# A change to a kernel

A Trainium2 kernel in raw Bass. Each change is traced through the code before it is run; then its result is given, and at the end why.

## The inputs

The reference program's inputs, by name, type and shape:

~~~text
L0_attn_x: float32 [4, 2048, 256]
L0_attn_norm_w: float32 [256]
L0_attn_norm_b: float32 [256]
L0_attn_in_proj_w: float32 [1024, 256]
L0_attn_conv_w_f: float32 [512, 1, 4]
L0_attn_conv_b_f: float32 [512]
L0_attn_x_proj_w_f: float32 [48, 512]
L0_attn_dt_proj_w_f: float32 [512, 16]
L0_attn_dt_proj_b_f: float32 [512]
L0_attn_A_log_f: float32 [512, 16]
L0_attn_D_f: float32 [512]
L0_attn_conv_w_r: float32 [512, 1, 4]
L0_attn_conv_b_r: float32 [512]
L0_attn_x_proj_w_r: float32 [48, 512]
L0_attn_dt_proj_w_r: float32 [512, 16]
L0_attn_dt_proj_b_r: float32 [512]
L0_attn_A_log_r: float32 [512, 16]
L0_attn_D_r: float32 [512]
L0_attn_out_proj_w: float32 [256, 512]
L0_ffn_attn_norm_w: float32 [256]
L0_ffn_ffn_norm_w: float32 [256]
L0_ffn_wq: float32 [256, 256]
L0_ffn_wk: float32 [64, 256]
L0_ffn_wv: float32 [64, 256]
L0_ffn_wo: float32 [256, 256]
L0_ffn_gate_w: float32 [8, 256]
L0_ffn_expert_w: float32 [8, 256, 256]
~~~

## The kernel

This version passes the check below. Parts that the changes do not touch are left out, as marked.

~~~python
import concourse.bass as bass
from concourse import mybir
from contextlib import ExitStack
F32 = mybir.dt.float32
BF16 = mybir.dt.bfloat16
ALU = mybir.AluOpType
ACT = mybir.ActivationFunctionType
AX = mybir.AxisListType
P = 128
C = 256
CK = C // P
CH = 512
# ... lines 13 to 17 left out
DI, DS, DTR = 512, 16, 16
DM = DI // P
TAPS = 4
HALO = TAPS - 1
WIN = CH + 2 * HALO
UNITS = DM * DS
class Phase:
# ... lines 25 to 28 left out
    def sb(self, name, shape, dtype=F32):
        return self.ctx.enter_context(self.nc.sbuf_tensor(f"{self.tag}_{name}", shape, dtype))
    def sem(self, name):
        self.sems.append(self.nc.alloc_semaphore(f"{self.tag}_{name}"))
        return self.sems[-1]
# ... lines 34 to 44 left out
def hold(eng, sem, value, passed):
    eng.wait_ge(sem, value)
    eng.sem_inc(passed, 1)
def rows(ap, i):
    return ap[bass.ds(i * CH, CH), :].rearrange("(t p) c -> p t c", p=P)
def cols(ap, i):
    return ap[:, bass.ds(i * CH, CH)].rearrange("(m p) t -> p m t", p=P)
def make_constants(nc, ident):
    with Phase(nc, "const") as ph:
        made = ph.sem("made")
# ... lines 55 to 63 left out
    NC = S // CH
# ... lines 65 to 67 left out
        sb, sem = ph.sb, ph.sem
        xs = sb("xs", [P, TT, C])
        tn = sb("tn", [P, TT, C])
        an = sb("an", [P, TT, C])
# ... lines 72 to 88 left out
        dve_passed, sp_passed = sem("dve_passed"), sem("sp_passed")
        t_ready, t_stored, a_ready = sem("t_ready"), sem("t_stored"), sem("a_ready")
        aT_ps, aT_sb, q_ps, k_ps, v_ps = sem("aT_ps"), sem("aT_sb"), sem("q_ps"), sem("k_ps"), sem("v_ps")
        high, rest, mid, low, v_ready = sem("high"), sem("rest"), sem("mid"), sem("low"), sem("v_ready")
        stored = sem("stored")
# ... lines 94 to 151 left out
                def split(i):
                    dve.wait_ge(q_ps, i + 1)
                    dve.wait_ge(high, 2 * i + 1)
                    nc.vector.tensor_tensor(qr[:, :, :], psum[:, 2:4, :], q3[:, 0, :, :], ALU.subtract).then_inc(rest, 1)
                    dve.wait_ge(high, 2 * i + 2)
                    nc.vector.tensor_tensor(kr[:, :], psum[0:KW, 4, :], k3[:, 0, :], ALU.subtract).then_inc(rest, 1)
                    dve.wait_ge(stored, STORES * i)
                    dve.wait_ge(mid, 2 * i + 1)
                    nc.vector.tensor_tensor(q3[:, 2, :, :], qr[:, :, :], q3[:, 1, :, :], ALU.subtract).then_inc(low, 1)
                    dve.wait_ge(mid, 2 * i + 2)
                    nc.vector.tensor_tensor(k3[:, 2, :], kr[:, :], k3[:, 1, :], ALU.subtract).then_inc(low, 1)
# ... lines 163 to 229 left out
def attention(nc, tag, psum, ident, qp, kp, v_in, ao, B, S):
    NT_Q = S // P
    NQB = S // CH
    N = B * KVH
    MROWS = REP * NT_Q
    NBUF = 3
# ... lines 236 to 244 left out
    NP = len(pieces)
    PB = 4
# ... lines 247 to 258 left out
    before = [0]
# ... lines 260 to 277 left out
    place = {use: n for n, use in enumerate(uses)}
# ... lines 279 to 292 left out
    with Phase(nc, tag) as ph:
        sb, sem = ph.sb, ph.sem
# ... lines 295 to 297 left out
        E = sb("e", [P, PB, REP, CH])
        O = sb("o", [P, CH])
        on = sb("on", [P, TT, REP, HD])
# ... lines 301 to 307 left out
        made, loaded = sem("made"), [sem(f"loaded{p}") for p in range(NBUF)]
        m_ps, m_red, n_max, mT_ps = sem("m_ps"), sem("m_red"), sem("n_max"), sem("mT_ps")
        m_high, m_rest, m_mid, m_low, m_in = sem("m_high"), sem("m_rest"), sem("m_mid"), sem("m_low"), sem("m_in")
        sp_passed, pool_passed, pe_passed = sem("sp_passed"), sem("pool_passed"), sem("pe_passed")
        s_ps, e_ready, masked, pv = sem("s_ps"), sem("e_ready"), sem("masked"), sem("pv")
        o_sb, oT_ps, recip, normed, stored = sem("o_sb"), sem("oT_ps"), sem("recip"), sem("normed"), sem("stored")
        BANK_O = 4
# ... lines 315 to 324 left out
                def load(it, par):
                    q, k, v = Q[par], K[par], V[par]
                    row = 0
                    for n in (3, 2, 1):
                        src = qp[bass.ds(it * REP, REP), 0:n, :, :]
                        sp.dma_start(q[row:row + n * HD, :, :], src.rearrange("h p d t -> (p d) h t")).then_inc(loaded[par], 16)
                        for r in range(n):
                            sp.dma_start(k[row + r * HD:row + (r + 1) * HD, :],
                                         kp[bass.ds(it, 1), 3 - n, :, :].rearrange("o d t -> (o d) t")).then_inc(loaded[par], 16)
                        row += n * HD
                    sp.dma_start(v[:, :, 0:HD], v_in[bass.ds(it, 1), :, :].rearrange("o (n p) d -> p (o n) d", p=P)
                                 ).then_inc(loaded[par], 16)
# ... lines 337 to 340 left out
                def store(it, qb):
                    b, g = it // KVH, it % KVH
                    sp.wait_ge(normed, it * NQB + qb + 1)
                    sp.dma_start(ao[bass.ds(b * S + qb * CH, CH), bass.ds(g * REP * HD, REP * HD)]
                                 .rearrange("(t p) c -> p t c", p=P),
                                 on[:, :, :, :].rearrange("p t h d -> p t (h d)")).then_inc(stored, 16)
# ... lines 347 to 547 left out
                def split(it):
                    dve.wait_ge(m_high, it + 1)
                    nc.vector.tensor_tensor(mr[:, :], psum[0:MROWS, turn_bank(("max", 0)), 0:P], m3[:, 0, :], ALU.subtract).then_inc(m_rest, 1)
                    dve.wait_ge(m_mid, it + 1)
                    nc.vector.tensor_tensor(m3[:, 2, :], mr[:, :], m3[:, 1, :], ALU.subtract).then_inc(m_low, 1)
# ... lines 553 to 581 left out
def ffn_out(nc, tag, psum, ident, ao, t_in, x, x_out, w_norm, woT, gateT, expT, n_chunks):
    NP = NE // 2
    GATE = 13
    ADDED0 = 6
    with Phase(nc, tag) as ph:
        sb, sem = ph.sb, ph.sem
# ... lines 588 to 598 left out
        lg, ex, sel = (sb(n, [P, TT, NE]) for n in ("lg", "ex", "sel"))
# ... lines 600 to 609 left out
        w_in, ones, masks, sp_passed = sem("w_in"), sem("ones"), sem("masks"), sem("sp_passed")
# ... lines 611 to 615 left out
        e_ps, added, r_ready, stored = sem("e_ps"), sem("added"), sem("r_ready"), sem("stored")
        BANK_A, BANK_O, BANK_L, BANKS_E = 0, 2, 2, (4, 5, 6, 7)
# ... lines 618 to 627 left out
                def load(i, par, first=False):
                    if not first:
                        hold(sp, aT_ps, i, sp_passed)
                        hold(sp, h_ready, 2 * i, sp_passed)
                    sp.dma_start(aos[:, :, :], rows(ao, i)).then_inc(at_in, 16)
                    sp.dma_start(ts[:, :, :], rows(t_in, i)).then_inc(at_in, 16)
                    if not first:
                        sp.wait_ge(r_ready, TT * (i - 1))
                    sp.dma_start(xs[par][:, :, :], rows(x, i)).then_inc(x_in[par], 16)
# ... lines 637 to 817 left out
def mamba_in(nc, tag, psum, ident, x, base, xp, zs, w_norm, b_norm, inT, B, S):
    NC = S // CH
    n_chunks = B * NC
    with Phase(nc, tag) as ph:
        sb, sem = ph.sb, ph.sem
        xs = sb("xs", [P, TT, C])
        sn = sb("sn", [P, TT, C])
        an = sb("an", [P, TT, C])
        bs = sb("bs", [P, TT, C])
# ... lines 827 to 836 left out
        dve_passed, sp_passed = sem("dve_passed"), sem("sp_passed")
        s_ready, a_ready, b_ready, b_stored = sem("s_ready"), sem("a_ready"), sem("b_ready"), sem("b_stored")
        aT_ps, aT_sb, x_ps, z_ps = sem("aT_ps"), sem("aT_sb"), sem("x_ps"), sem("z_ps")
        x_ready, z_ready, stored, zeroed = sem("x_ready"), sem("z_ready"), sem("stored"), sem("zeroed")
        with nc.Block() as block:
# ... lines 842 to 867 left out
            def _(dve):
                nc.vector.memset(zero[:, :, :], 0.0).then_inc(zeroed, 1)
                def norm(i):
# ... lines 871 to 891 left out
                    for t in range(TT):
                        dve.wait_ge(s_ready, TT * i + t + 1)
                        nc.vector.tensor_scalar(an[:, t, :], sn[:, t, :], rs[:, 1, t:t + 1], None,
                                                ALU.mult).then_inc(a_ready, 1)
                    dve.wait_ge(b_stored, 16 * i)
                    nc.vector.tensor_tensor(bs[:, :, :], xs[:, :, :], sn[:, :, :], ALU.add).then_inc(b_ready, 1)
                norm(0)
                def chunk(i, last):
                    if not last:
                        norm(i + 1)
                    dve.wait_ge(stored, 32 * i)
# ... lines 903 to 907 left out
            def _(pe):
                pe.wait_ge(w_in, 48)
                def chunk(i, last):
                    pe.wait_ge(aT_sb, CK * i)
                    for t in range(TT):
                        pe.wait_ge(a_ready, TT * i + t + 1)
                        for k in range(CK):
                            ins = nc.tensor.transpose(psum[:, k, t * P:(t + 1) * P], an[:, t, k * P:(k + 1) * P],
                                                      ident[:, :])
                    ins.then_inc(aT_ps, 1)
                    pe.wait_ge(aT_sb, CK * (i + 1))
                    for m in range(DM):
                        for half, bank, read, made in ((0, 2, x_ready, x_ps), (1, 4, z_ready, z_ps)):
                            if not (isinstance(i, int) and i == 0 and m < 2):
# ... lines 922 to 926 left out
                            ins.then_inc(made, 1)
# ... lines 928 to 934 left out
            def _(act):
# ... lines 936 to 940 left out
                def chunk(i, last):
                    act.wait_ge(aT_ps, i + 1)
                    act.wait_ge(z_ps, DM * i)
                    for k in range(CK):
                        nc.scalar.activation(aT[:, k, :], psum[:, k, :], ACT.Identity, scale=wn[:, k:k + 1],
                                             bias=bn[:, k:k + 1]).then_inc(aT_sb, 1)
                    if not last:
                        root(i + 1)
                    act.wait_ge(stored, 32 * i)
                    for m in range(DM):
                        act.wait_ge(z_ps, DM * i + m + 1)
                        nc.scalar.activation(zo[:, m, :], psum[:, 4 + m % 2, :], ACT.Silu).then_inc(z_ready, 1)
                root(0)
                looped(act, n_chunks, chunk)
def mamba_scan(nc, tag, psum, ident, reverse, xp, zs, y_other, y_out, conv_w, conv_b, xprojT, dtT, dt_b, a_log, d_w, B, S):
# ... lines 956 to 979 stand in the diff
        u = [sb(f"u{p}", [P, DM, CH]) for p in range(2)]
        dt = [sb(f"dt{p}", [P, DM, CH]) for p in range(2)]
        du = [sb(f"du{p}", [P, DM, CH]) for p in range(2)]
# ... lines 983 to 996 stand in the diff
        if reverse:
            yi = sb("yi", [P, DM, CH])
        cw, cb, tb, dw = sb("cw", [P, DM, TAPS]), sb("cb", [P, DM]), sb("tb", [P, DM]), sb("dw", [P, DM])
        cwd = sb("cwd", [P, DM, TAPS, P])
        dwd = sb("dwd", [P, DM, P])
# ... lines 1002 to 1022 stand in the diff
            if B > 1:
# ... lines 1024 to 1029 stand in the diff
                def load(i):
                    at = place(i)
                    sp.dma_start(win[:, :, :], xp[:, bass.ds(at // NC, 1), bass.ds((at % NC) * CH, WIN)]
                                 .rearrange("(m p) o t -> p m (o t)", p=P)).then_inc(win_in, 16)
# ... lines 1034 to 1062 stand in the diff
            def _(pool):
# ... lines 1064 to 1092 stand in the diff
            def _(pe):
# ... lines 1094 to 1182 stand in the diff
            def _(act):
                act.wait_ge(w_in, 112)
# ... lines 1185 to 1235 stand in the diff
                split(0, 0)
                middle(0, 0)
                for m in range(DM):
# ... lines 1239 to 1302 stand in the diff
                        ins = nc.vector.tensor_scalar(cwd[:, m, j, :], ident[:, :], cw[:, m, j:j + 1], None, ALU.mult)
                ins.then_inc(diags, 1)
                for m in range(DM):
                    ins = nc.vector.tensor_scalar(dwd[:, m, :], ident[:, :], dw[:, m:m + 1], None, ALU.mult)
# ... lines 1307 to 1370 stand in the diff
        ys = [sb(f"ys{p}", [P, DM, CH]) for p in range(2)]
        bs = [sb(f"bs{p}", [P, TT, C]) for p in range(2)]
        res = sb("res", [P, TT, C])
        wo = sb("wo", [P, DM, C])
        w_in, loaded = sem("w_in"), [sem("loaded_even"), sem("loaded_odd")]
        o_ps, added, stored = sem("o_ps"), sem("added"), sem("stored")
# ... lines 1377 to 1380 left out
        with nc.Block() as block:
            @block.sync
            def _(sp):
                def load(i, par, at):
                    sp.dma_start(ys[par][:, :, :], cols(y_in, at)).then_inc(loaded[par], 16)
                    sp.dma_start(bs[par][:, :, :], rows(base, at)).then_inc(loaded[par], 16)
                load(0, 0, 0)
                load(1, 1, 1)
                sp.dma_start(wo[:, :, :], outT.rearrange("(m p) n -> p m n", p=P)).then_inc(w_in, 16)
                def step(i, par):
                    sp.wait_ge(added, 2 * (i + 1))
                    sp.dma_start(rows(x_out, i), res[:, :, :]).then_inc(stored, 16)
                    load(i + 2, par, (i + 2) % n_chunks)
                phase_steps(sp, step)
                sp.wait_ge(stored, 16 * n_chunks)
# ... lines 1396 to 1411 left out
            def _(dve):
                def step(i, par):
                    dve.wait_ge(stored, 16 * i)
                    dve.wait_ge(loaded[par], 32 * (i // 2 + 1))
                    for n in range(2):
                        dve.wait_ge(o_ps, 2 * i + n + 1)
                        nc.vector.tensor_tensor(res[:, 2 * n:2 * n + 2, :],
                                                psum[:, 2 * par + n, :].rearrange("p (t c) -> p t c", t=2),
                                                bs[par][:, 2 * n:2 * n + 2, :], ALU.add).then_inc(added, 1)
                phase_steps(dve, step)
def macaron_block(nc, x, out, f, m, B, S):
    NT, N = B * S, B * S // CH
    scratch = lambda name, shape, dtype=F32: nc.dram_tensor(name, shape, dtype, kind="Internal").ap()
# ... lines 1425 to 1430 left out
    base = scratch("base", (NT, C))
    xp = scratch("xp", (DI, B, S + 2 * HALO))
    zs, y, yz = (scratch(n, (DI, NT)) for n in ("zs", "y", "yz"))
    with ExitStack() as ctx:
        psum = ctx.enter_context(nc.psum_tensor("psum", [P, 8, CH], F32))
        ident = ctx.enter_context(nc.sbuf_tensor("ident", [P, P], F32))
# ... lines 1437 to 1443 left out
        for tag, reverse, other, to in (("f", False, None, y), ("r", True, y, yz)):
# ... lines 1445 to 1448 left out
def kernel(**inputs):
# ... lines 1450 to 1453 left out
    B, S, _ = a["L0_attn_x"].shape
# ... lines 1455 to 1457 left out
    data = {"x": np.ascontiguousarray(a["L0_attn_x"].reshape(B * S, C))}
# ... lines 1459 to 1472 left out
    for part, arrays in (("", data), ("f_", ffn), ("m_", mamba)):
        aps[part] = {k: nc.dram_tensor(f"in_{part}{k}", w.shape, mybir.dt.from_np(w.dtype), kind="ExternalInput").ap()
# ... lines 1475 to 1480 left out
~~~

## The check

Each version is built for the chip and then run in the instruction-level simulator with its race detector on. The run must end, and the outputs must be finite and agree with the reference within bounds. A version can fail by a data race, a semaphore race, a deadlock, NaN or inf, wrong values, a read of memory that it has not written, or a refusal by the build. The simulator fills memory that was never written with NaN and refuses most reads of bytes that still belong to an earlier tile. The race detector takes semaphore waits and drains, with what follows from them, as order. Queue order serves between TensorE's matmuls and transposes, except in the row-tile case below; on another engine it does not order a compute instruction's write after an earlier compute instruction's read, whatever the distance. It also counts as data races, when nothing orders them, two engines on one PSUM bank and 32-partition quadrant, reads included; two matmuls from different row tiles of one tiling mode into one bank and quadrant; and two Pool instructions in which different Q7 cores both read or both write the same 16 partitions, the cores being counted from each operand's start partition. A wait on an engine's compute instruction covers its earlier compute instructions. Most reads of SBUF or PSUM bytes last written under another tensor's name are refused, padding included.

## Change 1, to the kernel above

~~~diff
--- before.py
+++ after.py
@@ -956,24 +956,24 @@
     NC = S // CH
     N = B * NC
     BC = 2 * DS
-    SEG = CH + 1
-    NH, CB = 4, 4
-    POOL_N = ()
-    assert NC % 2 == 0 and DS % NH == DS % CB == 0 and len(POOL_N) % 2 == 0 and all(n >= 3 for n in POOL_N)
+    UNIT = [(n, m) for n in range(DS) for m in range(DM)]
+    NH, NCS = 4, 8
+    POOL_N = (3, 6, 9, 12, 15)
     DVE_N = [n for n in range(DS) if n not in POOL_N]
-    data = slice(0, CH) if reverse else slice(1, SEG)
-    SEED = CH if reverse else 0
-    LAST = 0 if reverse else CH
+    assert NC % 2 == 0 and DS % NH == DS % NCS == 0 and all(n >= 3 for n in POOL_N)
+    LAST = 0 if reverse else CH - 1
     flip = slice(None, None, -1) if reverse else slice(None)
-    X0 = 4
-    row_bank = lambda n: 6 + n % 2
-    TAP_SLOTS, S_SILU, S_X, S_DT, S_EXP, S_DU = 7, 8, 9, 10, 12, 13
-    tap_slot = [z * TAP_SLOTS // (TAPS * DM) for z in range(TAPS * DM)]
-    def db_place(n):
-        return 2 if n in POOL_N else DVE_N.index(n) % 2
+    BANK_A, BANK_B, BANK_X = 4, 6, 7
+    PE_DT, PE_CONV, PE_X = 2, 7, 14
+    A_SPLIT, A_MID, A_SOFT, A_EXP, A_LN, A_CONV, A_SILU = 0, 1, 4, 9, 10, 9, 13
+    V_REST, V_LOW = 0, 1
+    G_ADD, G_DU = 10, 11
     def b_count(i, n):
         made = POOL_N if n in POOL_N else DVE_N
         return len(made) * i + sum(z <= n for z in made)
+    def b_turn(par, n):
+        made = POOL_N if n in POOL_N else DVE_N
+        return (par * (len(made) % 2) + made.index(n)) % 2
     with Phase(nc, tag) as ph:
         sb, sem = ph.sb, ph.sem
         win = sb("win", [P, DM, WIN])
@@ -983,14 +983,13 @@
         sp1 = sb("sp1", [P, DM, CH])
         bc = [sb(f"bc{p}", [3 * BC, CH], BF16) for p in range(2)]
         mid0 = sb("mid0", [BC, CH], BF16)
-        rest = sb("rest", [BC, CH])
         xd = sb("xd", [BC + DTR, CH])
-        sel = sb("sel", [3 * BC, BC, P], BF16)
-        db = [sb(f"db{p}", [P, DM, SEG]) for p in range(3 if POOL_N else 2)]
-        dec = [sb(f"dec{p}", [P, DM, SEG]) for p in range(2)]
-        h = [sb(f"h{p}", [P, DM, SEG]) for p in range(NH)]
-        cs = sb("cs", [P, CB, CH])
-        bs = sb("bs", [P, CH]) if POOL_N else None
+        sel = sb("sel", [3 * BC, DS, P], BF16)
+        db = [sb(f"db{p}", [P, DM, CH]) for p in range(2)]
+        dbp = sb("dbp", [P, DM, CH])
+        h = [sb(f"h{p}", [P, DM, CH]) for p in range(NH)]
+        cs = sb("cs", [P, NCS, CH])
+        bs = [sb(f"bs{p}", [P, CH]) for p in range(2)]
         state = sb("state", [P, DS, DM])
         zeros = sb("zeros", [P, DM])
         yo = sb("yo", [P, DM, CH])
@@ -1002,21 +1001,21 @@
         al, an = sb("al", [P, DM, DS]), sb("an", [P, DM, DS])
         wx = sb("wx", [P, DM, BC + DTR])
         wt = sb("wt", [BC + DTR, DI])
+        bcd = [nc.dram_tensor(f"{tag}_bcd{p}", (BC, CH), F32, kind="Internal").ap() for p in range(2)]
         sp_passed = sem("sp_passed")
         w_in, made, a_exp, a_neg, diags = sem("w_in"), sem("made"), sem("a_exp"), sem("a_neg"), sem("diags")
         cleared, win_in, cv_ps, cv_sb, u_ready = sem("cleared"), sem("win_in"), sem("cv_ps"), sem("cv_sb"), sem("u_ready")
         xp_ps, xd_sb, bc_high, bc_rest, bc_mid, bc_low = (sem(n) for n in ("xp_ps", "xd_sb", "bc_high", "bc_rest", "bc_mid", "bc_low"))
-        mid0_sb = sem("mid0_sb")
+        bc_out, c_in, b_in = sem("bc_out"), [sem(f"c_in{n}") for n in range(NCS)], [sem("b_in_even"), sem("b_in_odd")]
         dt_ps, dt_read, logs, dt_ready, du_ready = sem("dt_ps"), sem("dt_read"), sem("logs"), sem("dt_ready"), sem("du_ready")
-        b_ps, c_ps, b_sb, c_sb, decay = sem("b_ps"), sem("c_ps"), sem("b_sb"), sem("c_sb"), sem("decay")
-        dve_b, pool_b, seeded = sem("dve_b"), sem("pool_b"), sem("seeded")
+        b_ps, decay = sem("b_ps"), sem("decay")
+        dve_b, pool_b = sem("dve_b"), sem("pool_b")
         scanned, carried, hc_ready, summed = sem("scanned"), sem("carried"), sem("hc_ready"), sem("summed")
         y_done, y_read, stored = sem("y_done"), sem("y_read"), sem("stored")
         y_in, z_in, y_added = sem("y_in"), sem("z_in"), sem("y_added")
-        CLEARED = 2 + 2
-        HC0 = CB
+        NP = len(POOL_N)
         def place(i):
-            return (2 * N - 1 - i) % N if reverse else i % N
+            return (4 * N - 1 - i) % N if reverse else i % N
         def in_steps(eng, step):
             for r in range(NC):
                 step(r, r % 2, r == 0, r == 0, r == NC - 1)
@@ -1024,6 +1023,8 @@
                 with eng.Fori(0, B - 1) as b:
                     for r in range(NC):
                         step(b * NC + NC + r, r % 2, False, r == 0, r == NC - 1)
+        def chunk_of(i, par, n):
+            return (i, par, n) if n < DS else (i + 1, 1 - par, n - DS)
         with nc.Block() as block:
             @block.sync
             def _(sp):
@@ -1034,29 +1035,59 @@
                 def store(i):
                     hold(sp, y_read, DM * (i + 1), sp_passed)
                     sp.dma_start(cols(y_out, place(i)), yo[:, :, :]).then_inc(stored, 16)
-                def load_z(i):
-                    sp.dma_start(yo[:, :, :], cols(zs, place(i))).then_inc(z_in, 16)
+                def store_bc(i, par):
+                    hold(sp, xd_sb, i + 1, sp_passed)
+                    sp.dma_start(bcd[par], xd[0:BC, :]).then_inc(bc_out, 16)
+                def row_c(i, par, n):
+                    if n == 0:
+                        hold(sp, bc_out, 16 * (i + 1), sp_passed)
+                    sp.dma_start(cs[:, n % NCS, :], bcd[par][DS + n:DS + n + 1, :].to_broadcast([P, CH])).then_inc(c_in[n % NCS], 16)
+                def row_b(i, par, j):
+                    sp.dma_start(bs[(par * (NP % 2) + j) % 2][:, :], bcd[par][POOL_N[j]:POOL_N[j] + 1, :].to_broadcast([P, CH])
+                                 ).then_inc(b_in[(par * (NP % 2) + j) % 2], 16)
                 load(0)
                 for dst, src in ((cw[:, :, :], conv_w), (cb[:, :], conv_b), (tb[:, :], dt_b), (dw[:, :], d_w), (al[:, :, :], a_log),
                                  (wx[:, :, :], xprojT.rearrange("(m p) n -> p m n", p=P)), (wt[BC:BC + DTR, :], dtT)):
                     sp.dma_start(dst, src).then_inc(w_in, 16)
                 if reverse:
                     sp.dma_start(yi[:, :, :], cols(y_other, place(0))).then_inc(y_in, 16)
+                sp.wait_ge(cv_ps, DM)
+                load(1)
+                store_bc(0, 0)
+                for n in range(NCS):
+                    row_c(0, 0, n)
+                for j in range(2):
+                    row_b(0, 0, j)
                 def step(i, par, first, opens, ends):
-                    hold(sp, cv_ps, DM * (i + 1), sp_passed)
-                    load(i + 1)
-                    if not first:
-                        store(i - 1)
-                    if reverse:
-                        if not first:
-                            hold(sp, stored, 16 * i, sp_passed)
-                        load_z(i)
-                        hold(sp, y_added, DM * (i + 1), sp_passed)
-                        sp.dma_start(yi[:, :, :], cols(y_other, place(i + 1))).then_inc(y_in, 16)
+                    for n in range(DS):
+                        if n == 0:
+                            hold(sp, cv_ps, DM * (i + 2), sp_passed)
+                            load(i + 2)
+                        if n == 1:
+                            store_bc(i + 1, 1 - par)
+                        if n == 3 and not first:
+                            store(i - 1)
+                        if n == 5 and reverse:
+                            if not first:
+                                hold(sp, stored, 16 * i, sp_passed)
+                            sp.dma_start(yo[:, :, :], cols(zs, place(i))).then_inc(z_in, 16)
+                            hold(sp, y_added, DM * (i + 1), sp_passed)
+                            sp.dma_start(yi[:, :, :], cols(y_other, place(i + 1))).then_inc(y_in, 16)
+                        hold(sp, hc_ready, DS * i + n + 1, sp_passed)
+                        row_c(*chunk_of(i, par, n + NCS))
+                        if n in POOL_N:
+                            hold(sp, pool_b, b_count(i, n), sp_passed)
+                            j = POOL_N.index(n) + 2
+                            row_b(*((i, par, j) if j < NP else (i + 1, 1 - par, j - NP)))
                 in_steps(sp, step)
                 store(N - 1)
                 sp.wait_ge(stored, 16 * N)
-                sp.wait_ge(win_in, 16 * (N + 1))
+                sp.wait_ge(win_in, 16 * (N + 2))
+                sp.wait_ge(bc_out, 16 * (N + 1))
+                for n in range(NCS):
+                    sp.wait_ge(c_in[n], 16 * (DS // NCS * N + 1))
+                for p in range(2):
+                    sp.wait_ge(b_in[p], 16 * len(range(p, NP * N + 2, 2)))
                 if reverse:
                     sp.wait_ge(y_in, 16 * (N + 1))
             @block.gpsimd
@@ -1064,29 +1095,34 @@
                 pool.wait_ge(made, 1)
                 for part in range(3):
                     nc.gpsimd.affine_select(out=sel[:, :, :], in_=sel[:, :, :], compare_op=ALU.not_equal, fill=1.0,
-                                            base=-part * BC, pattern=[[-1, BC], [0, P]], channel_multiplier=1).then_inc(made, 1)
+                                            base=-part * BC, pattern=[[-1, DS], [0, P]], channel_multiplier=1).then_inc(made, 1)
                     pool.wait_ge(made, part + 2)
-                pool.sem_inc(hc_ready, HC0)
+                def softplus(i, par):
+                    pool.wait_ge(logs, 2 * (i + 1))
+                    nc.gpsimd.tensor_tensor(dt[par][:, :, :], sp1[:, :, :], dt[par][:, :, :], ALU.add).then_inc(dt_ready, 1)
                 def times_u(i, par):
                     pool.wait_ge(dt_ready, i + 1)
                     pool.wait_ge(u_ready, i + 1)
                     nc.gpsimd.tensor_tensor(du[par][:, :, :], dt[par][:, :, :], u[par][:, :, :], ALU.mult).then_inc(du_ready, 1)
                 def times_b(i, par, n):
-                    pool.wait_ge(b_sb, b_count(i, n))
-                    pool.wait_ge(scanned, DS * i + n - 3)
-                    nc.gpsimd.tensor_tensor(db[2][:, :, data], du[par][:, :, :], bs[:, :].unsqueeze(1).to_broadcast([P, DM, CH]),
+                    turn, j = b_turn(par, n), POOL_N.index(n)
+                    pool.wait_ge(b_in[turn], 16 * ((NP * i + j) // 2 + 1))
+                    pool.wait_ge(du_ready, i + 1)
+                    nc.gpsimd.tensor_tensor(dbp[:, :, :], du[par][:, :, :], bs[turn][:, :].unsqueeze(1).to_broadcast([P, DM, CH]),
                                             ALU.mult).then_inc(pool_b, 1)
+                softplus(0, 0)
                 times_u(0, 0)
                 def step(i, par, first, opens, ends):
                     for n in range(DS):
                         pool.wait_ge(carried, DS * i + n + 1)
-                        pool.wait_ge(c_sb, DS * i + n + 1)
-                        hb = h[n % NH][:, :, data]
-                        nc.gpsimd.tensor_tensor(hb, hb, cs[:, n % CB, :].unsqueeze(1).to_broadcast([P, DM, CH]), ALU.mult
-                                                ).then_inc(hc_ready, 1)
+                        pool.wait_ge(c_in[n % NCS], 16 * (DS // NCS * i + n // NCS + 1))
+                        nc.gpsimd.tensor_tensor(h[n % NH][:, :, :], h[n % NH][:, :, :],
+                                                cs[:, n % NCS, :].unsqueeze(1).to_broadcast([P, DM, CH]), ALU.mult).then_inc(hc_ready, 1)
                         if n + 3 in POOL_N:
                             times_b(i, par, n + 3)
-                        if n == S_DU:
+                        if n == G_ADD:
+                            softplus(i + 1, 1 - par)
+                        if n == G_DU:
                             times_u(i + 1, 1 - par)
                 in_steps(pool, step)
             @block.tensor
@@ -1094,89 +1130,85 @@
                 pe.wait_ge(w_in, 112)
                 pe.wait_ge(made, 4)
                 pe.wait_ge(diags, 2)
-                def conv(i, par, z):
-                    m, j = z // TAPS, z % TAPS
-                    if z == 0:
+                def conv(i, m):
+                    if m == 0:
                         pe.wait_ge(win_in, 16 * (i + 1))
-                        pe.wait_ge(dt_read, 2 * DM * i)
-                    if j == 0 and m >= 2:
-                        pe.wait_ge(cv_sb, DM * i + m - 1)
-                    off = 2 * HALO - j if reverse else j
-                    ins = nc.tensor.matmul(psum[:, X0 + m % 2, :], cwd[:, m, j, :], win[:, m, off:off + CH],
-                                           start=j == 0, stop=j == TAPS - 1)
-                    if j == TAPS - 1:
-                        ins.then_inc(cv_ps, 1)
+                        pe.wait_ge(dt_read, 2 * DM * i if not isinstance(i, int) or i > 0 else 0)
+                    else:
+                        pe.wait_ge(cv_sb, DM * i + m)
+                    for j in range(TAPS):
+                        off = 2 * HALO - j if reverse else j
+                        ins = nc.tensor.matmul(psum[:, BANK_X, :], cwd[:, m, j, :], win[:, m, off:off + CH],
+                                               start=j == 0, stop=j == TAPS - 1)
+                    ins.then_inc(cv_ps, 1)
                 def x_proj(i, par):
                     pe.wait_ge(u_ready, i + 1)
                     for m in range(DM):
-                        ins = nc.tensor.matmul(psum[0:BC + DTR, X0, :], wx[:, m, :], u[par][:, m, :],
+                        ins = nc.tensor.matmul(psum[0:BC + DTR, BANK_X, :], wx[:, m, :], u[par][:, m, :],
                                                start=m == 0, stop=m == DM - 1)
                     ins.then_inc(xp_ps, 1)
                 def dt_proj(i, m):
-                    pe.wait_ge(xd_sb, i + 1)
-                    if m >= 2:
-                        pe.wait_ge(dt_read, 2 * (DM * i + m - 1))
-                    nc.tensor.matmul(psum[:, X0 + m % 2, :], wt[BC:BC + DTR, m * P:(m + 1) * P], xd[BC:BC + DTR, :],
+                    if m == 0:
+                        pe.wait_ge(bc_mid, 2 * (i + 1))
+                        pe.wait_ge(bc_low, i + 1)
+                    else:
+                        pe.wait_ge(dt_read, 2 * (DM * i + m))
+                    nc.tensor.matmul(psum[:, BANK_X, :], wt[BC:BC + DTR, m * P:(m + 1) * P], xd[BC:BC + DTR, :],
                                      start=True, stop=True, tile_position=(BC, 0)).then_inc(dt_ps, 1)
-                def row_c(i, par, n):
+                def row_b(i, par, n):
                     if n == 0:
                         pe.wait_ge(bc_high, i + 1)
-                        pe.wait_ge(bc_mid, i + 1)
+                        pe.wait_ge(bc_mid, 2 * (i + 1))
                         pe.wait_ge(bc_low, i + 1)
-                    nc.tensor.matmul(psum[:, row_bank(n), :], sel[:, DS + n, :], bc[par][:, :], start=True, stop=True).then_inc(c_ps, 1)
-                def row_b(i, par, n):
-                    pe.wait_ge(c_sb, DS * i + n + 1)
-                    nc.tensor.matmul(psum[:, row_bank(n), :], sel[:, n, :], bc[par][:, :], start=True, stop=True).then_inc(b_ps, 1)
-                def row_is_free(i, n):
-                    pe.wait_ge(b_sb if n in POOL_N else dve_b, b_count(i, n))
-                def skip(i, first):
+                    nc.tensor.matmul(psum[:, BANK_B, :], sel[:, n, :], bc[par][:, :], start=True, stop=True).then_inc(b_ps, 1)
+                def next_row_b(i, par, n):
+                    pe.wait_ge(dve_b, b_count(i, n))
+                    after = n + 1
+                    while after % DS in POOL_N:
+                        after += 1
+                    row_b(*chunk_of(i, par, after))
+                def skip(i, par, first):
                     for m in range(DM):
                         if not first:
                             pe.wait_ge(y_read, DM * (i - 1) + m + 1)
-                        nc.tensor.matmul(psum[:, m, :], dwd[:, m, :], u[i_par[0]][:, m, :], start=True, stop=False)
+                        nc.tensor.matmul(psum[:, m, :], dwd[:, m, :], u[par][:, m, :], start=True, stop=False)
                     if reverse:
                         pe.wait_ge(y_in, 16 * (i + 1))
                         for m in range(DM):
                             nc.tensor.matmul(psum[:, m, :], ident[:, :], yi[:, m, :], start=False, stop=False).then_inc(y_added, 1)
                 def sum_state(i, n):
-                    pe.wait_ge(hc_ready, HC0 + DS * i + n + 1)
+                    pe.wait_ge(hc_ready, DS * i + n + 1)
                     for m in range(DM):
-                        ins = nc.tensor.matmul(psum[:, m, :], ident[:, :], h[n % NH][:, m, data], start=False, stop=n == DS - 1)
+                        ins = nc.tensor.matmul(psum[:, m, :], ident[:, :], h[n % NH][:, m, :], start=False, stop=n == DS - 1)
                         if n == DS - 1:
                             ins.then_inc(y_done, 1)
                     pe.sem_inc(summed, 1)
-                i_par = [0]
-                for z in range(TAPS * DM):
-                    conv(0, 0, z)
+                for m in range(DM):
+                    conv(0, m)
                 x_proj(0, 0)
                 for m in range(DM):
                     dt_proj(0, m)
-                row_c(0, 0, 0)
                 row_b(0, 0, 0)
-                row_c(0, 0, 1)
-                row_b(0, 0, 1)
+                for m in range(DM):
+                    conv(1, m)
+                x_proj(1, 1)
+                next_row_b(0, 0, 0)
                 def step(i, par, first, opens, ends):
-                    i_par[0] = par
-                    def later(n):
-                        return (i, par, n) if n < DS else (i + 1, 1 - par, n - DS)
-                    def earlier(n):
-                        return (i, n) if n >= 0 else (i - 1, n + DS)
                     for n in range(DS):
-                        for z in range(TAPS * DM):
-                            if tap_slot[z] == n:
-                                conv(i + 1, 1 - par, z)
-                        if n == S_X:
-                            x_proj(i + 1, 1 - par)
-                        for m in range(DM):
-                            if n == S_DT + m // 2:
-                                dt_proj(i + 1, m)
-                        row_is_free(i, n)
-                        row_c(*later(n + 2))
-                        row_b(*later(n + 2))
+                        if (n + 1) % DS not in POOL_N:
+                            next_row_b(*chunk_of(i, par, n + 1))
                         if n == 1:
-                            skip(i, first)
-                        if n or not first:
-                            sum_state(*earlier(n - 1))
+                            skip(i, par, first)
+                        if n:
+                            sum_state(i, n - 1)
+                        elif not first:
+                            sum_state(i - 1, DS - 1)
+                        if PE_DT <= n < PE_DT + DM:
+                            dt_proj(i + 1, n - PE_DT)
+                        if PE_CONV <= n < PE_CONV + DM:
+                            conv(i + 2, n - PE_CONV)
+                        if n == PE_X:
+                            x_proj(i + 2, par)
                 in_steps(pe, step)
                 sum_state(N - 1, DS - 1)
             @block.scalar
@@ -1185,51 +1217,39 @@
                 nc.scalar.activation(an[:, :, :], al[:, :, :], ACT.Exp).then_inc(a_exp, 1)
                 def conv_out(i, par, m):
                     act.wait_ge(cv_ps, DM * i + m + 1)
-                    nc.scalar.activation(u[par][:, m, :], psum[:, X0 + m % 2, :], ACT.Identity, bias=cb[:, m:m + 1]).then_inc(cv_sb, 1)
+                    nc.scalar.activation(u[par][:, m, :], psum[:, BANK_X, :], ACT.Identity, bias=cb[:, m:m + 1]).then_inc(cv_sb, 1)
                 def silu(i, par):
                     act.wait_ge(cv_sb, DM * (i + 1))
                     nc.scalar.activation(u[par][:, :, :], u[par][:, :, :], ACT.Silu).then_inc(u_ready, 1)
                 def split(i, par):
                     act.wait_ge(xp_ps, i + 1)
-                    act.wait_ge(bc_rest, i)
-                    nc.scalar.activation(xd[:, :], psum[0:BC + DTR, X0, :], ACT.Copy).then_inc(xd_sb, 1)
-                    act.wait_ge(xd_sb, i + 1)
-                    nc.scalar.activation(bc[par][0:BC, :], xd[0:BC, :], ACT.Copy).then_inc(bc_high, 1)
+                    act.wait_ge(bc_out, 16 * i)
+                    nc.scalar.activation(xd[:, :], psum[0:BC + DTR, BANK_X, :], ACT.Copy).then_inc(xd_sb, 1)
+                    nc.scalar.activation(bc[par][0:BC, :], psum[0:BC, BANK_X, :], ACT.Copy).then_inc(bc_high, 1)
                 def middle(i, par):
                     act.wait_ge(bc_rest, i + 1)
-                    nc.scalar.activation(bc[par][BC:2 * BC, :], rest[:, :], ACT.Copy).then_inc(bc_mid, 1)
+                    nc.scalar.activation(mid0[:, :], psum[0:BC, BANK_X, :], ACT.Copy).then_inc(bc_mid, 1)
+                    nc.scalar.activation(bc[par][BC:2 * BC, :], psum[0:BC, BANK_X, :], ACT.Copy).then_inc(bc_mid, 1)
                 def softplus_in(i, par, m):
                     act.wait_ge(dt_ps, DM * i + m + 1)
                     if m == 0:
                         act.wait_ge(dt_ready, i)
-                    nc.scalar.activation(sp1[:, m, :], psum[:, X0 + m % 2, :], ACT.Abs, bias=tb[:, m:m + 1]).then_inc(dt_read, 1)
-                    nc.scalar.activation(dt[par][:, m, :], psum[:, X0 + m % 2, :], ACT.Relu, bias=tb[:, m:m + 1]).then_inc(dt_read, 1)
+                    nc.scalar.activation(sp1[:, m, :], psum[:, BANK_X, :], ACT.Abs, bias=tb[:, m:m + 1]).then_inc(dt_read, 1)
+                    nc.scalar.activation(dt[par][:, m, :], psum[:, BANK_X, :], ACT.Relu, bias=tb[:, m:m + 1]).then_inc(dt_read, 1)
                 def softplus_exp(i):
                     act.wait_ge(dt_read, 2 * DM * (i + 1))
                     nc.scalar.activation(sp1[:, :, :], sp1[:, :, :], ACT.Exp, scale=-1.0).then_inc(logs, 1)
                 def softplus_ln(i):
                     act.wait_ge(logs, 2 * i + 1)
                     nc.scalar.activation(sp1[:, :, :], sp1[:, :, :], ACT.Ln, bias=1.0).then_inc(logs, 1)
-                def copy_c(i, n):
-                    act.wait_ge(c_ps, DS * i + n + 1)
-                    act.wait_ge(hc_ready, HC0 + DS * i + n - CB + 1)
-                    nc.scalar.activation(cs[:, n % CB, :], psum[:, row_bank(n), :], ACT.Copy).then_inc(c_sb, 1)
-                def copy_b(i, n):
-                    act.wait_ge(b_ps, DS * i + n + 1)
-                    act.wait_ge(pool_b, b_count(i, n) - 1)
-                    nc.scalar.activation(bs[:, :], psum[:, row_bank(n), :], ACT.Copy).then_inc(b_sb, 1)
-                def decays(i, par, n):
-                    if n == 0:
-                        act.wait_ge(dt_ready, i + 1)
-                    for m in range(DM):
-                        ins = nc.scalar.activation(dec[n % 2][:, m, data], dt[par][:, m, :], ACT.Exp, scale=an[:, m, n:n + 1])
-                    ins.then_inc(decay, 1)
-                def seed(i, n):
-                    act.wait_ge(carried, DS * (i - 1) + n + 1)
-                    nc.scalar.activation(db[db_place(n)][:, :, SEED], state[:, n, :], ACT.Copy).then_inc(seeded, 1)
                 def carry(n, ends):
                     kept = zeros[:, :] if ends else h[n % NH][:, :, LAST]
                     nc.scalar.activation(state[:, n, :], kept, ACT.Copy).then_inc(carried, 1)
+                def read_y(i, m):
+                    act.wait_ge(y_done, DM * i + m + 1)
+                    if m == 0:
+                        act.wait_ge(stored, 16 * i)
+                    nc.scalar.activation(yo[:, m, :], psum[:, m, :], ACT.Copy).then_inc(y_read, 1)
                 for m in range(DM):
                     conv_out(0, 0, m)
                 silu(0, 0)
@@ -1239,64 +1259,51 @@
                     softplus_in(0, 0, m)
                 softplus_exp(0)
                 softplus_ln(0)
-                copy_c(0, 0)
-                copy_c(0, 1)
+                for m in range(DM):
+                    conv_out(1, 1, m)
+                silu(1, 1)
                 act.wait_ge(a_neg, 1)
-                act.wait_ge(cleared, CLEARED)
-                nc.scalar.activation(db[db_place(0)][:, :, SEED], state[:, 0, :], ACT.Copy).then_inc(seeded, 1)
-                decays(0, 0, 0)
+                act.wait_ge(cleared, 2)
                 def step(i, par, first, opens, ends):
-                    def later(n):
-                        return (i, par, n) if n < DS else (i + 1, 1 - par, n - DS)
-                    for n in range(DS):
-                        if n or not first:
-                            act.wait_ge(scanned, DS * i + n)
+                    for k, (n, m) in enumerate(UNIT):
+                        if k >= 2 or not first:
+                            act.wait_ge(scanned, UNITS * i + k - 1)
+                        if k == 0:
+                            act.wait_ge(dt_ready, i + 1)
+                        if m == 1 and (n or not first):
+                            act.wait_ge(scanned, UNITS * i + DM * n)
                             carry((n - 1) % DS, ends if n else opens)
-                        i1, par1, n1 = later(n + 1)
-                        if n + 1 < DS and first:
-                            nc.scalar.activation(db[db_place(n1)][:, :, SEED], state[:, n1, :], ACT.Copy).then_inc(seeded, 1)
-                        else:
-                            seed(i1, n1)
-                        decays(i1, par1, n1)
-                        i2, par2, n2 = later(n + 2)
-                        copy_c(i2, n2)
-                        if n2 in POOL_N:
-                            copy_b(i2, n2)
+                        nc.scalar.activation(psum[:, BANK_A + k % 2, :], dt[par][:, m, :], ACT.Exp, scale=an[:, m, n:n + 1]
+                                             ).then_inc(decay, 1)
                         if not reverse and n == 1 and not first:
-                            read_y(i - 1)
-                        for m in range(DM):
-                            if n == tap_slot[m * TAPS + TAPS - 1] + 1:
-                                conv_out(i + 1, 1 - par, m)
-                        if n == S_SILU:
-                            silu(i + 1, 1 - par)
-                        if n == S_X:
+                            read_y(i - 1, m)
+                        if m != 1:
+                            continue
+                        if n == A_SPLIT:
                             split(i + 1, 1 - par)
-                        if n == S_X + 1:
+                        if n == A_MID:
                             middle(i + 1, 1 - par)
-                        for m in range(DM):
-                            if n == S_DT + m // 2:
-                                softplus_in(i + 1, 1 - par, m)
-                        if n == S_EXP:
+                        if A_SOFT <= n < A_SOFT + DM:
+                            softplus_in(i + 1, 1 - par, n - A_SOFT)
+                        if n == A_EXP:
                             softplus_exp(i + 1)
+                        if n == A_LN:
                             softplus_ln(i + 1)
-                def read_y(i):
-                    for m in range(DM):
-                        act.wait_ge(y_done, DM * i + m + 1)
-                        if m == 0:
-                            act.wait_ge(stored, 16 * i)
-                        nc.scalar.activation(yo[:, m, :], psum[:, m, :], ACT.Copy).then_inc(y_read, 1)
+                        if A_CONV <= n < A_CONV + DM:
+                            conv_out(i + 2, par, n - A_CONV)
+                        if n == A_SILU:
+                            silu(i + 2, par)
                 in_steps(act, step)
-                act.wait_ge(scanned, DS * N)
+                act.wait_ge(scanned, UNITS * N)
                 carry(DS - 1, True)
                 if not reverse:
-                    read_y(N - 1)
+                    for m in range(DM):
+                        read_y(N - 1, m)
             @block.vector
             def _(dve):
                 nc.vector.memset(sel[:, :, :], 0.0).then_inc(made, 1)
                 nc.vector.memset(state[:, :, :], 0.0).then_inc(cleared, 1)
                 nc.vector.memset(zeros[:, :], 0.0).then_inc(cleared, 1)
-                for p in range(2):
-                    nc.vector.memset(dec[p][:, :, SEED], 0.0).then_inc(cleared, 1)
                 dve.wait_ge(w_in, 112)
                 for m in range(DM):
                     for j in range(TAPS):
@@ -1307,64 +1314,54 @@
                 ins.then_inc(diags, 1)
                 dve.wait_ge(a_exp, 1)
                 nc.vector.tensor_scalar(an[:, :, :], an[:, :, :], -1.0, None, ALU.mult).then_inc(a_neg, 1)
-                def split(i, par):
+                dve.wait_ge(cleared, 2)
+                def split_rest(i, par):
+                    dve.wait_ge(xd_sb, i + 1)
                     dve.wait_ge(bc_high, i + 1)
-                    dve.wait_ge(bc_mid, i)
-                    nc.vector.tensor_tensor(rest[:, :], xd[0:BC, :], bc[par][0:BC, :], ALU.subtract).then_inc(bc_rest, 1)
-                    dve.wait_ge(bc_rest, i + 1)
-                    nc.vector.tensor_copy(mid0[:, :], rest[:, :]).then_inc(mid0_sb, 1)
-                    dve.wait_ge(mid0_sb, i + 1)
-                    nc.vector.tensor_tensor(bc[par][2 * BC:3 * BC, :], rest[:, :], mid0[:, :], ALU.subtract).then_inc(bc_low, 1)
-                def softplus(i, par):
-                    dve.wait_ge(logs, 2 * (i + 1))
-                    nc.vector.tensor_tensor(dt[par][:, :, :], sp1[:, :, :], dt[par][:, :, :], ALU.add).then_inc(dt_ready, 1)
+                    nc.vector.tensor_tensor(psum[0:BC, BANK_X, :], psum[0:BC, BANK_X, :], bc[par][0:BC, :], ALU.subtract).then_inc(bc_rest, 1)
+                def split_low(i, par):
+                    dve.wait_ge(bc_mid, 2 * (i + 1))
+                    nc.vector.tensor_tensor(bc[par][2 * BC:3 * BC, :], psum[0:BC, BANK_X, :], mid0[:, :], ALU.subtract).then_inc(bc_low, 1)
                 def times_b(i, par, n):
-                    if n in POOL_N:
-                        return
-                    dve.wait_ge(b_ps, DS * i + n + 1)
+                    dve.wait_ge(b_ps, b_count(i, n))
                     if n == 0:
                         dve.wait_ge(du_ready, i + 1)
-                    nc.vector.tensor_tensor(db[db_place(n)][:, :, data], du[par][:, :, :],
-                                            psum[:, row_bank(n), :].unsqueeze(1).to_broadcast([P, DM, CH]), ALU.mult).then_inc(dve_b, 1)
-                def read_y(i):
-                    dve.wait_ge(z_in, 16 * (i + 1))
-                    for m in range(DM):
-                        dve.wait_ge(y_done, DM * i + m + 1)
-                        nc.vector.tensor_tensor(yo[:, m, :], psum[:, m, :], yo[:, m, :], ALU.mult).then_inc(y_read, 1)
-                split(0, 0)
-                softplus(0, 0)
+                    nc.vector.tensor_tensor(db[b_turn(par, n)][:, :, :], du[par][:, :, :],
+                                            psum[:, BANK_B, :].unsqueeze(1).to_broadcast([P, DM, CH]), ALU.mult).then_inc(dve_b, 1)
+                def read_y(i, m):
+                    if m == 0:
+                        dve.wait_ge(z_in, 16 * (i + 1))
+                    dve.wait_ge(y_done, DM * i + m + 1)
+                    nc.vector.tensor_tensor(yo[:, m, :], psum[:, m, :], yo[:, m, :], ALU.mult).then_inc(y_read, 1)
+                split_rest(0, 0)
+                split_low(0, 0)
                 times_b(0, 0, 0)
                 def step(i, par, first, opens, ends):
-                    def later(n):
-                        return (i, par, n) if n < DS else (i + 1, 1 - par, n - DS)
-                    for n in range(DS):
-                        i1, par1, n1 = later(n + 1)
-                        if n:
-                            dve.wait_ge(scanned, DS * i + n)
-                        elif not first:
-                            dve.wait_ge(scanned, DS * i)
-                        times_b(i1, par1, n1)
+                    for k, (n, m) in enumerate(UNIT):
+                        if m == 0:
+                            if (n + 1) % DS not in POOL_N:
+                                if k or not first:
+                                    dve.wait_ge(scanned, UNITS * i + k)
+                                times_b(*chunk_of(i, par, n + 1))
+                            if not first:
+                                dve.wait_ge(carried, DS * (i - 1) + n + 1)
+                            if n >= NH or not first:
+                                dve.wait_ge(summed, DS * i + n - NH + 1)
+                            dve.wait_ge(pool_b if n in POOL_N else dve_b, b_count(i, n))
+                        made_b = dbp if n in POOL_N else db[b_turn(par, n)]
+                        dve.wait_ge(decay, UNITS * i + k + 1)
+                        nc.vector.tensor_tensor_scan(h[n % NH][:, m, flip], psum[:, BANK_A + k % 2, flip], made_b[:, m, flip],
+                                                     state[:, n, m:m + 1], ALU.mult, ALU.add).then_inc(scanned, 1)
                         if reverse and n == 1 and not first:
-                            read_y(i - 1)
-                        dve.wait_ge(decay, DS * i + n + 1)
-                        dve.wait_ge(seeded, DS * i + n + 1)
-                        if n in POOL_N:
-                            dve.wait_ge(pool_b, b_count(i, n))
-                        else:
-                            dve.wait_ge(dve_b, b_count(i, n))
-                        if n >= NH or not first:
-                            dve.wait_ge(summed, DS * i + n - NH + 1)
-                        nc.vector.tensor_tensor_scan(h[n % NH][:, :, :].rearrange("p m t -> p (m t)")[:, flip],
-                                                     dec[n % 2][:, :, :].rearrange("p m t -> p (m t)")[:, flip],
-                                                     db[db_place(n)][:, :, :].rearrange("p m t -> p (m t)")[:, flip],
-                                                     0.0, ALU.mult, ALU.add).then_inc(scanned, 1)
-                        if n == S_X:
-                            split(i + 1, 1 - par)
-                        if n == S_EXP:
-                            softplus(i + 1, 1 - par)
+                            read_y(i - 1, m)
+                        if m == 3 and n == V_REST:
+                            split_rest(i + 1, 1 - par)
+                        if m == 3 and n == V_LOW:
+                            split_low(i + 1, 1 - par)
                 in_steps(dve, step)
                 if reverse:
-                    read_y(N - 1)
+                    for m in range(DM):
+                        read_y(N - 1, m)
 def mamba_out(nc, tag, psum, y_in, base, x_out, outT, n_chunks):
     with Phase(nc, tag) as ph:
         sb, sem = ph.sb, ph.sem
~~~

### Trace

**1. Hunks in order.**
- Constants: `POOL_N = (3, 6, 9, 12, 15)`, `NCS = 8`; banks A 4/5, B 6, X 7; new slot numbers; `b_turn`.
- Buffers: `dec`, `rest`, the seed column and `db[2]` go; `dbp`, two `bs`, an 8-slot `cs` and DRAM `bcd[2]` arrive; `sel` covers only DS rows.
- Semaphores: `bc_out`, `c_in[8]`, `b_in[2]` are new; `seeded`, `c_ps`, `b_sb`, `c_sb`, `mid0_sb` go.
- SP: stores B/C rows to `bcd`, broadcasts rows back, loads windows two chunks ahead.
- Pool: softplus add, `times_u`, `times_b` into `dbp`, products with `cs`.
- PE: all projections through bank 7, B rows through bank 6, conv two chunks ahead.
- ACT: decays into banks 4/5 per unit. DVE: scan per (n, m) with `state` as initial value, and the split inside bank 7.

**2. Space.** win 8288, u/dt/du 49152, sp1 8192, bc 2048, mid0 1024, xd 2048, sel 4096, db 16384, dbp 8192, h 32768, cs 16384, bs 4096, state and zeros 272, yo and yi 16384, cwd 8192, dwd 2048, the small weights about 3440, ident 512: about 183.5 kB against 208 KiB usable. It fits. The phase allocates 47 semaphores.

**3. Operand rules.** `split_rest` reads fp32 bank 7 and SBUF bc and writes fp32 PSUM; `split_low` reads bank 7 and mid0. Each has one PSUM tensor input, all starting at partition 0. The scan has PSUM decay, SBUF `made_b` and a [P,1] initial. The Trainium skill's PSUM page allows one PSUM tensor input to VectorE and 4-byte writes. Pool touches only SBUF. The DMAs touch SBUF and DRAM.

**4. `sel`.** The value is `-32*part + p - n`, zero at p = 32*part+n, with n<16: exactly the B rows of the three parts. Memset makes `made` 1, Pool makes it 4, PE waits 4.

**5. Bank 7, chunk 0.** conv(0,0) waits 0; conv(0,m) waits `cv_sb` m; x_proj waits `u_ready` 1, behind `cv_sb` 4. ACT reads twice (`xd_sb`, `bc_high`); DVE waits both before writing the remainder. ACT waits `bc_rest` 1 and reads twice, `bc_mid` 2. DVE waits 2, then `bc_low` 1. dt_proj(0,0) waits both; dt_proj m waits `dt_read` 2m; conv(1,0) waits `dt_read` 8. Does the row-tile change at (BC,0) rely on queue order? No: each switch into or out of dt_proj has a semaphore wait. A middle chunk repeats this with 8(i+2).

**6. Could an old reader lose `xd`, `bc` or `mid0`?** split(i+1) waits `bc_out` 16(i+1), so store_bc(i) is done. dt_proj's reads are behind `dt_ps`. bc[1-par] was last read by row_b(i-1,14), issued before x_proj(i+1), so `xp_ps` i+2 covers it. mid0: `bc_rest` i+1 follows DVE's split_low(i). The removed `bc_rest` wait guarded DVE's read of xd, which no longer exists.

**7. DRAM rows.** row_c n=0 holds `bc_out` 16(i+1). row_b for chunk i+1 starts at n=12 (j=5), after that hold at n=8. Overwriting bcd[1-par] at step i, n=1: SP has held `hc_ready` 16i+1, and Pool waited `c_in` for all 16 rows of i-1 before that. `pool_b` at (i-1,15) covers the B rows.

**8. `c_in` and `b_in`.** Slot k at (i,n) waits 16(2i+n//8+1); row n+8 is issued only after `hc_ready` of n, so one DMA per semaphore is in flight. `bs`: the running index t=5i+j has parity (par+j)%2 because NC is even, and the wait is 16(t//2+1). Refill follows `pool_b` of the previous user. Totals: 2N+1 per `c_in`, 5N+2 over `b_in`, `bc_out` N+1, `win_in` N+2; the end waits match.

**9. Banks 4/5.** Unit k waits `scanned` 64i+k-1, so unit k-2, same bank, is read. At k=0 of a later chunk this is 64i-1: units through 62 of the former chunk. 64 is even, so parity continues.

**10. Bank 6.** Rows issued: 0 and 1 in the prologue; step n=0 gives 2, n=1 gives 4, n=3 gives 5, n=4 gives 7, n=6 gives 8, n=7 gives 10, n=9 gives 11, n=10 gives 13, n=12 gives 14, n=13 gives (i+1,0), n=15 gives (i+1,1). Each waits for `dve_b` of the row before it, and `b_ps` counts 11 per chunk as `b_count` does.

**11. `db` and `dbp`.** 11 is odd, so `b_turn` adds par; row 14 (par 0) uses slot 0 and the next row 0 slot 1. times_b waits `scanned` 64i+k before reusing the older slot. Pool writes dbp for n+3 after `carried` of n: for row 6, after row 3's scans. The scan waits `pool_b` or `dve_b`.

**12. State and h.** carry(n) waits all four scans of n; Pool waits `carried`, PE `hc_ready`, and DVE reuses h after `summed` of n-4. The next chunk's scan waits `carried` 16(i-1)+n+1. Chunk 0 reads zeros behind `cleared` 2. `opens` at n=0 clears row 15 of a finished sequence. `sem_inc(summed)` is a sequencer increment, and the Trainium skill's PSUM page warns that one on a nop may fire before the matmul ends. The line stays, guarding the same h reuse with the same value; how `sem_inc` is lowered is not printed, so this is residual doubt.

**13. `dt`, `sp1`, `u`, `du`.** softplus_in(i+1) waits `dt_ready` i+1, so Pool has read sp1. ACT's own reads of dt[1-par] in chunk i-1 are closed by `scanned`, since DVE waited `decay`. Exp waits all `dt_read` before `logs`, so Pool sees Relu too. conv_out(i+2) writes u[par] after `cv_ps`, issued behind skip(i) at n=1; times_u(i) is closed through `du_ready` and `scanned`. du[1-par] is rewritten at Pool n=11, after the `carried` chain.

**14. Does a cycle form?** PE at n=3 stalls in dt_proj(1) until ACT n=4, m=1, needing `scanned` 16. DVE row 3 needs B row 4, issued at PE n=1, and dbp from Pool n=0. PE at n=8 stalls in conv(1) until ACT n=9, needing `scanned` 36; row 8 was issued at PE n=6, and summed(4) came at n=5. DVE row 9 needs row 10 in the bank: issued at PE n=7. x_proj at n=14 needs silu at ACT n=13, hence `scanned` 52; row 13 was issued at PE n=10, dbp 12 at Pool n=9. ACT's middle at n=1 needs split_rest at DVE (0,3), four units behind. No cycle.

**15. Output and edges.** skip(i) at n=1 waits `y_read` of i-1; that needs `y_done` from PE n=0 and carry 15 from ACT n=0, both earlier. SP stores at n=3 and loads z at n=5 after `stored` 16i; DVE needs that z one chunk later. In the prologue load(1) follows `cv_ps` 4, store_bc(0) follows `xd_sb` 1, and ACT's split(1) then finds `bc_out` 16. At the last step chunk N gets xd, dt, du and row 0, so the trailing waits are met; `place` stays nonnegative to N+1.

**16. Weighing.** No certain or possible fault was found. The riskiest new access is DVE's in-place write of bank 7 between ACT's reads and PE's dt_proj. It is closed by `dve.wait_ge(bc_high, i + 1)`, `act.wait_ge(bc_rest, i + 1)` and `pe.wait_ge(bc_low, i + 1)`. Residual doubt lies in the one-row DRAM broadcast and `sem_inc`. The forecast is a pass.

Verdict before the run: it passes the check (chance of passing: 85 in 100).

### Result

The version passed the check. It also gave the right result on a Trainium2 chip.

## Why change 1 passed

A near version failed with a semaphore race:

~~~text
SemaphoreRace: Pool (I-14414) waits for semaphore $118 scan_f_c_in >= 16, which can be met by SP (I-13511) (incremented it to 16) and also by SP (I-13518) (incremented it to 128): on hardware the wait may pass after either.
~~~

From that version to this one:

~~~diff
--- before.py
+++ after.py
@@ -1007,5 +1007,5 @@
         cleared, win_in, cv_ps, cv_sb, u_ready = sem("cleared"), sem("win_in"), sem("cv_ps"), sem("cv_sb"), sem("u_ready")
         xp_ps, xd_sb, bc_high, bc_rest, bc_mid, bc_low = (sem(n) for n in ("xp_ps", "xd_sb", "bc_high", "bc_rest", "bc_mid", "bc_low"))
-        bc_out, c_in, b_in = sem("bc_out"), sem("c_in"), [sem("b_in_even"), sem("b_in_odd")]
+        bc_out, c_in, b_in = sem("bc_out"), [sem(f"c_in{n}") for n in range(NCS)], [sem("b_in_even"), sem("b_in_odd")]
         dt_ps, dt_read, logs, dt_ready, du_ready = sem("dt_ps"), sem("dt_read"), sem("logs"), sem("dt_ready"), sem("du_ready")
         b_ps, decay = sem("b_ps"), sem("decay")
@@ -1042,5 +1042,5 @@
                     if n == 0:
                         hold(sp, bc_out, 16 * (i + 1), sp_passed)
-                    sp.dma_start(cs[:, n % NCS, :], bcd[par][DS + n:DS + n + 1, :].to_broadcast([P, CH])).then_inc(c_in, 16)
+                    sp.dma_start(cs[:, n % NCS, :], bcd[par][DS + n:DS + n + 1, :].to_broadcast([P, CH])).then_inc(c_in[n % NCS], 16)
                 def row_b(i, par, j):
                     sp.dma_start(bs[(par * (NP % 2) + j) % 2][:, :], bcd[par][POOL_N[j]:POOL_N[j] + 1, :].to_broadcast([P, CH])
@@ -1085,5 +1085,6 @@
                 sp.wait_ge(win_in, 16 * (N + 2))
                 sp.wait_ge(bc_out, 16 * (N + 1))
-                sp.wait_ge(c_in, 16 * (DS * N + NCS))
+                for n in range(NCS):
+                    sp.wait_ge(c_in[n], 16 * (DS // NCS * N + 1))
                 for p in range(2):
                     sp.wait_ge(b_in[p], 16 * len(range(p, NP * N + 2, 2)))
@@ -1115,5 +1116,5 @@
                     for n in range(DS):
                         pool.wait_ge(carried, DS * i + n + 1)
-                        pool.wait_ge(c_in, 16 * (DS * i + n + 1))
+                        pool.wait_ge(c_in[n % NCS], 16 * (DS // NCS * i + n // NCS + 1))
                         nc.gpsimd.tensor_tensor(h[n % NH][:, :, :], h[n % NH][:, :, :],
                                                 cs[:, n % NCS, :].unsqueeze(1).to_broadcast([P, DM, CH]), ALU.mult).then_inc(hc_ready, 1)
~~~

The weakest place is the prologue: `for n in range(NCS): row_c(0, 0, n)` starts eight broadcasts that no wait separates. In the near version all eight add 16 to one `c_in`, and 8 × 16 = 128. That matches the message: I-13511 brings it to 16, I-13518 to 128, and Pool's first wait, for 16, may be met by either. They are likely the row 0 and row 7 loads.

The rule is in the Trainium skill's page on DMA: a DMA's up to 16 engines finish independently, and DMAs in flight together on one semaphore can fill each other's count, so each in-flight slot needs its own. On a chip Pool could then read `cs` row 0 before it has landed (not run).

In this version `.then_inc(c_in[n % NCS], 16)` gives each slot its own count. The refill `row_c(*chunk_of(i, par, n + NCS))` comes after `hold(sp, hc_ready, DS * i + n + 1, sp_passed)`. Pool's product for row n raises that value only after its wait on `c_in[n % NCS]`, so each semaphore has one DMA in flight. Pool waits 16 for row 0, 32 for row 8 and 48 for the next chunk's row 0. The last total is 16(2N + 1).

The trace in hindsight. The forecast was right. Step 8 decided it: "one DMA per semaphore is in flight", closed by the `hc_ready` hold. Step 16 ranked bank 7 as the riskiest access and left `c_in` out. Step 14 is false in "four units behind": ACT reaches `middle` at unit (1,1), k = 5, and `split_rest` follows unit (0,3), k = 3, so two; the wait `scanned` 64i + 4 before it still rules out a cycle. Step 6 is off by one on `mid0`: `bc_rest` i + 1 is raised by `split_rest(i)`, which comes before `split_low(i)`; `middle(i + 1)` waits `bc_rest` i + 2, which does follow `split_low(i)`, so the access is still safe. Step 1 is false in listing `db[2]` among buffers that go: with `POOL_N = ()` only two `db` existed. The space sum, 183520 bytes, and the 47 semaphores recount correctly. Step 12 left open how `sem_inc` is lowered, which is not printed; the chip's right result shows no harm there in that run. The pass settles the one-row broadcast.

To carry over. When a change puts several DMAs in flight into the slots of a ring, check that each slot that is waited for separately has its own semaphore and that a refill is issued only after the consumer's read of that slot, which comes after its wait on it, has completed.
